# A change to a kernel

A Trainium2 kernel in raw Bass. Each change is traced through the code before it is run; then its result is given, and at the end why.

## The inputs

The reference program's inputs, by name, type and shape:

~~~text
x: float32 [64, 32, 128]
cond_1024: float32 [64, 128]
L0_cond_Wx: float32 [128, 128]
L0_cond_Wh: float32 [128, 128]
L0_cond_b: float32 [128]
L0_ffn_ws1: float32 [128, 128]
L0_ffn_bs1: float32 [128]
L0_ffn_ws2: float32 [128, 128]
L0_ffn_bs2: float32 [128]
L0_ffn_We1: float32 [31, 128, 128]
L0_ffn_Be1: float32 [31, 128]
L0_ffn_We2: float32 [31, 128, 128]
L0_ffn_Be2: float32 [31, 128]
L0_ffn_Wr: float32 [128, 31]
L0_ffn_br: float32 [31]
L1_cond_gate_w: float32 [384, 4]
L1_cond_gate_b: float32 [4]
L1_cond_time_w: float32 [128, 8]
L1_cond_time_b: float32 [8]
L1_cond_ew1: float32 [4, 128, 512]
L1_cond_eb1: float32 [4, 512]
L1_cond_ew2: float32 [4, 512, 128]
L1_cond_eb2: float32 [4, 128]
L1_cond_sw1: float32 [128, 512]
L1_cond_sb1: float32 [512]
L1_cond_sw2: float32 [512, 128]
L1_cond_sb2: float32 [128]
L1_ffn_gate_w: float32 [8, 128]
L1_ffn_w1: float32 [8, 128, 512]
L1_ffn_b1: float32 [8, 512]
L1_ffn_w2: float32 [8, 512, 128]
L1_ffn_b2: float32 [8, 128]
~~~

## The kernel

This version passes the check below. Parts that the changes do not touch are left out, as marked.

~~~python
from contextlib import ExitStack
import concourse.bass as bass
from concourse import mybir
ACT = mybir.ActivationFunctionType
ALU = mybir.AluOpType
AX = mybir.AxisListType.X
F32 = mybir.dt.float32
F32R = mybir.dt.float32r
BF16 = mybir.dt.bfloat16
I32 = mybir.dt.int32
U32 = mybir.dt.uint32
B, T, D = 64, 32, 128
NT = B * T
P = 128
TILES = NT // P
C0 = 512
J0 = NT // C0
C1 = 1024
E0, K0 = 31, 3
N0 = E0 + 1
EC, KC = 4, 2
NC_ = EC + 1
EF, KF = 8, 2
FC = 4
H = FC * P
GW = 32
# ... lines 27 to 30 left out
R_BC = R_B0 + N0
R_BF = R_BC + NC_ * FC
R_YC = R_BF + EF * FC
# ... lines 34 to 36 left out
SQ = 3
T0 = 4 * SQ
N_TOK0 = T0 * P
TR = 256
STR0 = N_TOK0 + TR
M0 = N_TOK0 // TR - 1
DYN0 = (N_TOK0 * K0 - K0) // TR
# ... lines 44 to 49 stand in the diff
N_A = J0 + NA
LAG0 = 3
# ... lines 52 to 58 stand in the diff
    return (0, SQ)[u] if u < 2 else (u + 1) % 2
def columns(e, q):
    a, b = q * C0, (q + 1) * C0
# ... lines 62 to 91 left out
STATIC = EF
# ... lines 93 to 98 left out
KB = 1024
WR = 4
def build(nc, x, cond, Wx, Wh, rb, ws1, bs1, ws2, bs2, We1, Be1, We2, Be2, Wr, br,
          cgw, cgb, ctw, ctb, ew1, eb1, ew2, eb2, sw1, sb1, sw2, sb2, fgw, fw1, fb1, fw2, fb2, out):
    ctx = ExitStack()
    with ctx:
        TOP = 207 * KB
        base = (nc.sbuf_base + 63) // 64 * 64
        ctx.enter_context(nc.sbuf_tensor("arena", [P, TOP // 4], F32))
        def at(name, offset, shape, dt):
            return nc.alloc_sbuf_tensor_at(name, shape, dt, offset=base + offset)
# ... lines 110 to 119 left out
        def sem(name):
            return ctx.enter_context(nc.semaphore(name))
        x_f = at("x_f", 0, [P, NT], F32)
        xrow_a = at("xrow_a", 96 * KB, [P, XR, 2, ROW], F32)
        xrow_b = at("xrow_b", 8 * KB, [P, NTAU - XR, 2, ROW], F32)
        h_f = at("h_f", 8 * KB, [P, NT], F32)
        c_f = at("c_f", 8 * KB, [P, NT], F32)
        w1d = at("w1d", 74 * KB, [P, 2, 2, H], F32R)
        in_hi = at("in_hi", 16 * KB, [P, NT], F32R)
        in_lo = at("in_lo", 24 * KB, [P, NT], F32R)
        hid2h = at("hid2h", 16 * KB, [P, FC, TS], F32R)
# ... lines 131 to 138 stand in the diff
        rawf_b = at("rawf_b", 84 * KB, [P, 2, H], F32)
        yg = at("yg", 109 * KB, [P, 2, C0], F32)
        g0a = at("g0a", 64 * KB, [P, 2, NG0, C0], F32)
        g0c = at("g0c", 8 * KB, [P, 2, 2, C0], F32)
        wc1 = at("wc1", 64 * KB, [P, NC_, 2, H], F32R)
        wc2 = at("wc2", 84 * KB, [P, NC_, 2, H], F32R)
        rawc1 = at("rawc1", 64 * KB, [P, NC_, 2, H], F32)
        rawc2 = at("rawc2", 84 * KB, [P, NC_, 2, H], F32)
# ... lines 147 to 154 stand in the diff
        hid_lo = at("hid_lo", 138 * KB, [P, RING, C0], F32R)
        wf1 = at("wf1", 150 * KB, [P, EF, 2, H], F32R)
        gates_T = at("gates_T", 167 * KB, [GW, NT], F32)
        stage0 = at("stage0", 84 * KB, [P, T0, D], F32)
        xr_a = at("xr_a", 16 * KB, [P, XR0 // 2, 2, D], F32)
# ... lines 160 to 169 stand in the diff
        bsb = at("bsb", 85 * KB, [P, 2, 2, D], F32)
        o2 = at("o2", 88 * KB, [P, TILES, D], F32)
        obias = at("obias", 88 * KB, [P, TILES, D], F32)
# ... lines 173 to 176 left out
        R0 = 90 * KB
# ... lines 178 to 180 left out
        taken = at("taken", R0 + 6 * KB, [P, TILES, GW], BF16)
# ... lines 182 to 184 left out
        take8 = at("take8", R0 + 12 * KB + 512, [P, TILES, 8], F32)
        ssum = at("ssum", R0 + 13 * KB, [P, TILES], F32)
        rsum = at("rsum", R0 + 13 * KB + 64, [P, TILES], F32)
# ... lines 188 to 194 stand in the diff
        cols = sb("cols", [P, ROWS], F32)
        ident = sb("ident", [P, P], F32)
        wx = sb("wx", [D, D], F32)
# ... lines 198 to 229 left out
        slot0 = sb("slot0", [P, T0, E0], F32)
        tops = sb("tops", [P, T0, 8], F32)
        idxy = sb("idxy", [P, T0, K0], I32)
        y_first = sb("y_first", [P, E0], F32)
        y_later = sb("y_later", [P, E0], F32)
        idx0 = sb("idx0", [P, T0, K0], I32)
        g3 = sb("g3", [P, T0, K0], F32)
        kk0 = sb("kk0", [P, M0], F32)
        base0 = sb("base0", [P, E0], F32)
        run0 = sb("run0", [P, E0], F32)
        u_cnt = sb("u_cnt", [P, E0], F32)
        u_m = sb("u_m", [P, E0], F32)
        u_end = sb("u_end", [P, E0], F32)
        u_e = sb("u_e", [1, DYN0], F32)
        u_off = sb("u_off", [1, DYN0], F32)
        u_real = sb("u_real", [1, DYN0], F32)
        tab0 = sb("tab0", [1, 2, DYN0], I32)
# ... lines 247 to 265 left out
        cf = sb("cf", [P, 32], F32)
# ... lines 267 to 281 left out
        ps = ctx.enter_context(nc.psum_tensor("ps", [P, 8, 512], F32))
        bank = lambda n: ps[:, n, :]
# ... lines 284 to 296 left out
        s_w0 = sem("s_w0")
        s_w0b = sem("s_w0b")
        s_wc = sem("s_wc")
        s_wc2 = sem("s_wc2")
        s_b2 = sem("s_b2")
        s_gd = sem("s_gd")
# ... lines 303 to 317 left out
        s_const = sem("s_const")
# ... lines 319 to 331 left out
        s_h = sem("s_h")
        s_inhi = sem("s_inhi")
        s_inlo = sem("s_inlo")
        s_res = sem("s_res")
# ... lines 336 to 339 left out
        s_gates = sem("s_gates")
# ... lines 341 to 354 stand in the diff
        s_sum0 = sem("s_sum0")
        s_back = sem("s_back")
# ... lines 357 to 364 stand in the diff
        s_x1lo = sem("s_x1lo")
        s_wcl = sem("s_wcl")
# ... lines 367 to 400 left out
        s_tab = sem("s_tab")
        s_tr = sem("s_tr")
        s_xhi = sem("s_xhi")
        s_xlo = sem("s_xlo")
        s_m1 = sem("s_m1")
# ... lines 406 to 417 left out
        def xr0(t):
            k = t % XR0
# ... lines 420 to 430 stand in the diff
            return nc.values_load_multi_w_load_instructions(
# ... lines 432 to 440 left out
        def added(eng, t):
            eng.wait_ge(s_sa[t % 2], 16 * 4 * K0 + 32 * (t // 2 + 1))
        def xrow(t):
            return xrow_a[:, t, :, :] if t < XR else xrow_b[:, t - XR, :, :]
        def merge(eng, parts):
            added(eng, NTAU - 1)
            for k in parts:
                eng.dma_start(o1[:, 4 * k:4 * k + 4, :], out_p[:, 4 * k:4 * k + 4, :]).then_inc(s_yst[k], 16)
            for k in parts:
                eng.wait_ge(s_sum, k + 1)
# ... lines 451 to 464 left out
        def _(sp):
# ... lines 466 to 485 left out
            assert len(small) == N_SMALL
# ... lines 487 to 500 stand in the diff
            past = multi(tabf[0:1, :], mybir.EngineType.SP, E0 * STR0)
            def fill(e):
                sp.dma_start(rows0(xd[bass.ds(past[e], TR), :]), zero0[:]).then_inc(s_fill, 16)
# ... lines 504 to 514 left out
            sp.dma_start(gt_d, gates_T[:, SQ * C0:NT]).then_inc(s_gd, 16)
            sp.wait_ge(s_gd, 16)
# ... lines 517 to 621 left out
        def _(pool):
# ... lines 623 to 631 left out
            def link(ins):
                made[0] += 1
                ins.then_inc(s_pk, 1)
                pool.wait_ge(s_pk, made[0])
# ... lines 636 to 647 left out
            link(G.tensor_scalar(base0[:], cf[:, 0:E0], float(STR0), 1.0, ALU.mult, ALU.add))
            link(G.tensor_copy(run0[:], base0[:]))
            link(G.memset(empty9[:], 0.0))
# ... lines 651 to 661 stand in the diff
                for i in range(4 * q, 4 * q + 4):
                    for k in range(K0):
                        G.indirect_dma_start(
# ... lines 665 to 722 stand in the diff
            for i in range(T0):
                for k in range(K0):
                    G.indirect_dma_start(
                        out=ygat[:, i, k, :], out_offset=None, in_=yd,
                        in_offset=bass.IndirectOffsetOnAxis(ap=idxy[:, i, k:k + 1].bitcast(U32), axis=0),
                        bounds_check=NT0 * TR - 1, oob_is_err=False).then_inc(s_gath[i // 4], 16)
            pool.wait_ge(s_back, SQ)
# ... lines 730 to 780 left out
        def _(act):
            A = nc.scalar
            act.dma_start(wx[:], Wx).then_inc(s_rnnw, 16)
            act.dma_start(rb_c[:], rb.unsqueeze(1)).then_inc(s_rnnw, 16)
# ... lines 785 to 789 left out
            def in_high(q):
# ... lines 791 to 804 stand in the diff
                A.activation(h_f[:, t * B:(t + 1) * B], ps[:, t % 2, 0:B], ACT.Tanh,
                             bias=rb_c[:, 0:1]).then_inc(s_h, 1)
# ... lines 807 to 816 stand in the diff
            def item0(n):
                e, q = DENSE[n]
# ... lines 819 to 859 stand in the diff
                else:
# ... lines 861 to 874 stand in the diff
                act.wait_ge(s_x1, SQ + k + 1)
                A.activation(in_hi[:, cut], x_f[:, cut], ACT.Copy).then_inc(s_x1hi, 1)
            x1_hi(0)
            x1_hi(1)
            def tokens_out(g):
                i, n, _ = GROUPS[g]
                act.wait_ge(s_ctp, g + 1)
                A.activation(stage[:, i:i + n, 0:D], bank(3)[:, 0:n * D].rearrange("p (i d) -> p i d", d=D),
                             ACT.Copy).then_inc(s_ctk, 1)
            for u in range(NU):
                e, q, lo, hi = UNITS[u]
                for f in range(FC):
                    n = FC * u + f
                    src = bank(4 + n % 4)[:, lo:hi]
                    bias = cols[:, R_BC + e * FC + f:R_BC + e * FC + f + 1]
# ... lines 890 to 895 left out
                    if not cast_by_vector(u, f):
                        if n >= RING:
                            act.wait_ge(s_y, n - RING + 1)
                        A.activation(hid_hi[:, n % RING, lo:hi], src, ACT.Gelu_apprx_tanh,
                                     bias=bias).then_inc(s_hia, 1)
# ... lines 901 to 979 left out
        def _(dve):
            chain = [0]
            def link(ins):
                chain[0] += 1
                ins.then_inc(s_v, 1)
                dve.wait_ge(s_v, chain[0])
# ... lines 986 to 1049 left out
            def stage_out(q):
                dve.wait_ge(s_htp, q + 1)
                V.tensor_copy(stage0[:, 4 * q:4 * q + 4, :].rearrange("p i d -> p (i d)"),
                              bank(4 + q % 2)).then_inc(s_st0, 1)
            def places0(q):
# ... lines 1055 to 1061 left out
                for i in range(4 * q, 4 * q + 4):
                    V.max(tops[:, i, :], slot0[:, i, :]).then_inc(s_v, 1)
                    chain[0] += 1
                dve.wait_ge(s_v, chain[0])
                V.tensor_scalar(idx0[:, cut, :], tops[:, cut, 0:K0], -1.0, None, ALU.add).then_inc(s_idx, 1)
                V.tensor_tensor(run0[:], run0[:], ranks[:, 4, :], ALU.add).then_inc(s_run, 1)
# ... lines 1068 to 1097 stand in the diff
                dve.wait_ge(s_v, chain[0])
                V.tensor_scalar(idxy[:], tops[:, :, 0:K0], -1.0, None, ALU.add).then_inc(s_idx, 1)
            def gates3(q):
                cut = slice(4 * q, 4 * q + 4)
                link(V.tensor_tensor(which[:], sloty[:, cut, :].unsqueeze(2).broadcast_to([P, 4, K0, E0]),
                                     tops[:, cut, 0:K0].unsqueeze(3).broadcast_to([P, 4, K0, E0]), ALU.is_equal))
                link(V.tensor_tensor(which[:], which[:], gates[:, cut, 0:E0].unsqueeze(2).broadcast_to([P, 4, K0, E0]),
                                     ALU.mult))
# ... lines 1106 to 1116 stand in the diff
                route0(q, 0)
                if q < SQ:
# ... lines 1119 to 1125 left out
                if q == 1:
                    biases_and_modulation()
# ... lines 1128 to 1133 stand in the diff
                k = n - J0
                if n < N_A:
                    dve.wait_ge(s_g0a[k // NG0 % 2], 16 * (k // NG0 // 2 + 1))
# ... lines 1137 to 1151 stand in the diff
                V.tensor_tensor(x_f[:, cut], x_f[:, cut], bank(q), ALU.add).then_inc(s_x1, 1)
            def combine(q, part):
                tiles = range(4 * q + 2 * part, 4 * q + 2 * part + 2)
                dve.wait_ge(s_gath[q], 16 * (4 * K0 + (T0 * K0 if q == 2 else 0)))
                for k in range(K0):
                    for i in tiles:
                        if k == 0:
                            op = V.tensor_scalar(ygat[:, i, 0, :], ygat[:, i, 0, :], g3[:, i, 0:1], None, ALU.mult)
                        else:
                            op = V.scalar_tensor_tensor(ygat[:, i, 0, :], ygat[:, i, k, :], g3[:, i, k:k + 1],
                                                        ygat[:, i, 0, :], ALU.mult, ALU.add)
                        if k < K0 - 1:
                            op.then_inc(s_v, 1)
                            chain[0] += 1
                        else:
# ... lines 1167 to 1195 stand in the diff
                    dve.wait_ge(s_yst[t % 4], 16 * (t // 4))
# ... lines 1197 to 1220 stand in the diff
                dve.wait_ge(s_res, 4)
                if q < SQ:
                    dve.wait_ge(s_back, q + 1)
                else:
                    dve.wait_ge(s_y0, N_ITEMS0)
                V.tensor_tensor(x_f[:, cut], x_f[:, cut], bank(q), ALU.add).then_inc(s_x1, 1)
            def x1_lo(k):
# ... lines 1228 to 1230 left out
                V.tensor_tensor(in_lo[:, cut], x_f[:, cut], in_hi[:, cut].bitcast(F32), ALU.subtract).then_inc(s_x1lo, 1)
# ... lines 1232 to 1428 left out
            dve.wait_ge(s_tab, 5)
            _, expert_of = nc.values_load_multi_w_load_instructions(
# ... lines 1431 to 1437 stand in the diff
                dve.wait_ge(s_exf, t + 1)
# ... lines 1439 to 1447 left out
                V.tensor_tensor(g_f[:, t % 4, :].unsqueeze(2), exf[:, t % 4, :, e], rsum_f[:].unsqueeze(2),
                                ALU.mult).then_inc(s_g, 1)
# ... lines 1450 to 1484 left out
        def _(pe):
            M = nc.tensor
            def mm3(o, wts, src, start=True, stop=True):
                (wa, wb), (va, vb) = wts, src
                M.matmul(o, wa, va, start=start, stop=False, skip_group_check=True)
                M.matmul(o, wa, vb, start=False, stop=False, skip_group_check=True)
                return M.matmul(o, wb, va, start=False, stop=stop, skip_group_check=True)
# ... lines 1492 to 1517 left out
            def gates_turn(q, k):
# ... lines 1519 to 1534 left out
            def ranks0(q):
# ... lines 1536 to 1540 left out
                M.matmul(to[:, 0:4, :], below[:], taken[:, 4 * q:4 * q + 4, 0:E0], start=True, stop=False,
                         skip_group_check=True)
                for i in range(4):
                    op = M.matmul(to[:, i + 1:5, :], ones_b[:],
                                  taken[:, 4 * q + i:4 * q + i + 1, 0:E0].broadcast_to([P, 4 - i, E0]),
                                  start=False, stop=i == 3, skip_group_check=True)
                op.then_inc(s_rk, 1)
            between = {t: [] for t in range(T + 1)}
# ... lines 1549 to 1555 stand in the diff
                between[i // 2].append((x_tile, i))
# ... lines 1557 to 1563 stand in the diff
                    pe.wait_ge(s_cond, 1)
                    prev = cond2[:, 0, :]
                else:
                    pe.wait_ge(s_h, t)
# ... lines 1568 to 1574 stand in the diff
                    work[0](*work[1:])
                if t == 18:
                    pe.wait_ge(s_small, 16 * N_SMALL)
                    M.transpose(ps[:, 6, 128:128 + ROWS], rows[:], ident[0:ROWS, 0:ROWS]).then_inc(s_rowp, 1)
# ... lines 1579 to 1582 left out
            pe.wait_ge(s_h, T)
            logits(3, 3)
            for work in between[T]:
                work[0](*work[1:])
# ... lines 1587 to 1607 stand in the diff
                    pe.wait_ge(s_lg, 4)
                M.matmul(bank(j), be2[:], gates_T[:, j * C0:(j + 1) * C0], start=True, stop=False,
                         skip_group_check=True)
# ... lines 1611 to 1619 left out
            def turn0(t):
                pe.wait_ge(s_ld[t % XR0], 16 * (t // XR0 + 1))
                if t >= 2:
                    pe.wait_ge(s_xlo, t - 1)
# ... lines 1624 to 1626 left out
                op.then_inc(s_tr, 1)
            def first0(t):
                pe.wait_ge(s_xlo, t + 1)
# ... lines 1630 to 1661 stand in the diff
                turn0(t)
            for n in range(N_A - LAG0, N_A):
                second0(n)
            pe.wait_ge(s_tab, 3)
            expert_of0 = multi(tab0[0:1, 1, :], mybir.EngineType.PE, E0)
# ... lines 1667 to 1673 left out
            def back(q):
                pe.wait_ge(s_sum0, 4 * q + 4)
                if q < 2:
                    pe.wait_ge(s_yo, NT0 - 1 + q)
# ... lines 1678 to 1854 left out
def kernel(**inputs):
# ... lines 1856 to 1861 left out
    for name in _INS:
        a = _np.ascontiguousarray(inputs[name])
        arrays[f"in_{name}_dram"] = a
        args.append(nc.dram_tensor(f"in_{name}_dram", a.shape, _mybir.dt.from_np(a.dtype), kind="ExternalInput").ap())
    args.append(nc.dram_tensor("out_0_dram", (B, T, D), F32, kind="ExternalOutput").ap())
# ... lines 1867 to 1869 left out
~~~

## The check

Each version is built for the chip and then run in the instruction-level simulator with its race detector on. The run must end, and the outputs must be finite and agree with the reference within bounds. A version can fail by a data race, a semaphore race, a deadlock, NaN or inf, wrong values, a read of memory that it has not written, or a refusal by the build. The simulator fills memory that was never written with NaN and refuses most reads of bytes that still belong to an earlier tile.

## Change 1, to the kernel above

~~~diff
--- before.py
+++ after.py
@@ -44,6 +44,7 @@
 NT0 = E0 + DYN0
 ROWS0 = E0 * STR0 + TR
 XR0 = 12
+WC_AT = list(range(8, 28, 4)) + list(range(32, 47, 3))
 DENSE = [(0, q) for q in range(J0)] + [(e, SQ) for e in range(1, N0)]
 N_ITEMS0 = len(DENSE)
 NA = 15
@@ -52,7 +53,6 @@
 NG0 = 5
 ORDER = [0, SQ] + list(range(1, SQ))
 N_BLK = N0 // 4
-VB = 4
 Q1 = NT // C0
 SEEN = {0: (0, NT), 1: (0, NT), 2: None, 3: (T_HEAD * B, NT), 4: (0, NT)}
 def y_bank(u):
@@ -131,8 +131,7 @@
         hid2l = at("hid2l", 20 * KB, [P, FC, TS], F32R)
         xs_hl = at("xs_hl", 24 * KB, [P, 3, 2, TS], F32R)
         w1 = at("w1", 32 * KB, [P, 2, N0, D], F32R)
-        w2 = at("w2", 135 * KB, [P, 2, N0, D], F32R)
-        raw1 = at("raw1", 48 * KB, [P, N0, D], F32)
+        raw1 = at("raw1", 135 * KB, [P, N0, D], F32)
         raw2 = at("raw2", 151 * KB, [P, N0, D], F32)
         wf2 = at("wf2", 32 * KB, [P, EF, FC, 2, P], F32R)
         rawf_a = at("rawf_a", 64 * KB, [P, 2, H], F32)
@@ -147,8 +146,6 @@
         b2diag = at("b2diag", 0, [P, TILES, D], F32)
         xtok = at("xtok", 114 * KB, [P, 2, 4, D], F32)
         hid0 = at("hid0", 109 * KB, [P, 3, C0], F32)
-        hid_hi0 = at("hid_hi0", 115 * KB, [P, 4, C0], F32R)
-        hid_lo0 = at("hid_lo0", 123 * KB, [P, 3, C0], F32R)
         yg0 = at("yg0", 129 * KB, [P, 3, C0], F32)
         hid = at("hid", 118 * KB, [P, 4, C0], F32)
         hid_hi = at("hid_hi", 126 * KB, [P, RING, C0], F32R)
@@ -160,10 +157,8 @@
         xr_b = at("xr_b", 24 * KB, [P, XR0 // 2, 2, D], F32)
         yr = at("yr", 167 * KB, [P, 4, 2, D], F32)
         hr = at("hr", 171 * KB, [P, 3, TR], F32)
-        xs0 = at("xs0", 175 * KB, [P, 3, 2, TR], F32R)
-        hr_hi = at("hr_hi", 181 * KB, [P, 3, TR], F32R)
-        hr_lo = at("hr_lo", 184 * KB, [P, 3, TR], F32R)
-        w1d0 = at("w1d0", 187 * KB, [P, 2, 2, D], F32R)
+        xs0 = at("xs0", 175 * KB, [P, 3, TR], F32)
+        w1d0 = at("w1d0", 187 * KB, [P, 2, D], F32)
         zero0 = at("zero0", 189 * KB, [P, 2, D], F32)
         ygat = at("ygat", 168 * KB, [P, T0, K0, D], F32)
         ysb = at("ysb", 82 * KB, [P, 3, 2, D], F32)
@@ -188,7 +183,7 @@
         u_cmp = at("u_cmp", R0 + 2 * KB, [P, E0, E0], F32)
         u_past = at("u_past", R0 + 7 * KB, [1, DYN0, E0], F32)
         u_pm = at("u_pm", R0 + 9 * KB + 512, [1, DYN0, E0], F32)
-        sloty = at("sloty", R0 + 7 * KB, [P, T0, E0], F32)
+        sloty = at("sloty", R0 + 12 * KB, [P, T0, E0], F32)
         later = at("later", R0 + 9 * KB + 512, [P, T0, E0], F32)
         which = at("which", R0 + 2 * KB, [P, 4, K0, E0], F32)
         rows = sb("rows", [ROWS, P], F32)
@@ -341,14 +336,13 @@
         s_gTp = sem("s_gTp")
         s_gT = sem("s_gT")
         s_v = sem("s_v")
-        s_whi = [sem(f"s_whi{k}") for k in range(2)]
-        s_wlv = [sem(f"s_wlv{k}") for k in range(2)]
-        s_wlp = [sem(f"s_wlp{k}") for k in range(2)]
+        s_whi = sem("s_whi")
+        s_wlo = sem("s_wlo")
+        s_wch = sem("s_wch")
         s_htp = sem("s_htp")
         s_st0 = sem("s_st0")
         s_w1d0 = sem("s_w1dz")
         s_thi = sem("s_thi")
-        s_tlo = sem("s_tlo")
         s_ty = sem("s_ty")
         s_yo = sem("s_yo")
         s_g3 = sem("s_g3")
@@ -357,8 +351,6 @@
         s_z0 = sem("s_z0")
         s_hid0 = sem("s_hid0")
         s_hg0 = sem("s_hg0")
-        s_hi0 = sem("s_hi0")
-        s_lo0 = sem("s_lo0")
         s_y0 = sem("s_y0")
         s_x1 = sem("s_x1")
         s_x1hi = sem("s_x1hi")
@@ -420,11 +412,6 @@
             return (xr_a, xr_b)[k // (XR0 // 2)][:, k % (XR0 // 2), :, :]
         def z_bank(n):
             return 4 + (n if n < N_A else n - N_A) % 4
-        def low_of(eng, layer, e):
-            if e // 4 < VB:
-                eng.wait_ge(s_wlv[layer], e // 4 + 1)
-            else:
-                eng.wait_ge(s_wlp[layer], e // 4 - VB + 1)
         def rows0(r):
             return r.rearrange("(p a) d -> p a d", a=2)
         def multi(row, engine, most):
@@ -487,14 +474,10 @@
             for dst, src in small:
                 sp.dma_start(dst, src).then_inc(s_small, 16)
             half = N0 // 2
-            for first, raw, routed, shared in ((True, raw1, We1, ws1), (True, raw2, We2, ws2),
-                                               (False, raw1, We1, ws1), (False, raw2, We2, ws2)):
-                if first:
-                    sp.dma_start(raw[:, 0, :], shared).then_inc(s_w0, 16)
-                    sp.dma_start(raw[:, 1:half, :], routed[0:half - 1].rearrange("e k f -> k e f")).then_inc(s_w0, 16)
-                else:
-                    sp.dma_start(raw[:, half:N0, :],
-                                 routed[half - 1:E0].rearrange("e k f -> k e f")).then_inc(s_w0b, 16)
+            for raw, routed, shared, landed in ((raw1, We1, ws1, s_w0), (raw2, We2, ws2, s_w0b)):
+                sp.dma_start(raw[:, 0, :], shared).then_inc(landed, 16)
+                sp.dma_start(raw[:, 1:half, :], routed[0:half - 1].rearrange("e k f -> k e f")).then_inc(landed, 16)
+                sp.dma_start(raw[:, half:N0, :], routed[half - 1:E0].rearrange("e k f -> k e f")).then_inc(landed, 16)
             sp.wait_ge(s_away, 2)
             sp.dma_start(rows0(xd[E0 * STR0:ROWS0, :]), zero0[:]).then_inc(s_fill, 16)
             sp.wait_ge(s_tab, 1)
@@ -651,11 +634,6 @@
             G.memset(empty9[:, :, D:D + 1].bitcast(I32), AWAY).then_inc(s_away, 1)
             pool.wait_ge(s_xp, TILES)
             G.memset(zero0[:], 0.0).then_inc(s_away, 1)
-            def in_low(q):
-                cut = slice(q * C0, (q + 1) * C0)
-                pool.wait_ge(s_inhi, q + 1)
-                G.tensor_tensor(in_lo[:, cut], h_f[:, cut], in_hi[:, cut].bitcast(F32),
-                                ALU.subtract).then_inc(s_inlo, 1)
             def scatter0(q):
                 pool.wait_ge(s_idx, q + 1)
                 pool.wait_ge(s_st0, q + 1)
@@ -665,58 +643,29 @@
                             out=xd, out_offset=bass.IndirectOffsetOnAxis(ap=idx0[:, i, k:k + 1].bitcast(U32), axis=0),
                             in_=stage0[:, i, :], in_offset=None, bounds_check=ROWS0 - 1, oob_is_err=False
                         ).then_inc(s_disp, 16)
-            in_low(0)
-            scatter0(0)
-            in_low(1)
-            in_low(2)
-            scatter0(1)
-            in_low(3)
-            scatter0(2)
-            for b in range(VB, N_BLK):
-                for layer, (w, raw) in enumerate(((w1, raw1), (w2, raw2))):
-                    pool.wait_ge(s_whi[layer], b + 1)
-                    cut = slice(4 * b, 4 * b + 4)
-                    G.tensor_tensor(w[:, 1, cut, :], raw[:, cut, :], w[:, 0, cut, :].bitcast(F32),
-                                    ALU.subtract).then_inc(s_wlp[layer], 1)
-            for q in range(4):
+            def residual(q):
                 cut = slice(q * C0, (q + 1) * C0)
-                pool.wait_ge(*((s_x1, q + 1) if q < SQ else (s_h, T)))
                 G.tensor_tensor(x_f[:, cut], x_f[:, cut], h_f[:, cut], ALU.add).then_inc(s_res, 1)
-            def split_c(w, raws, e):
-                raw = raws[:, e, 1, :]
-                link(G.tensor_copy(w[:, e, 0, :], raw))
-                G.tensor_tensor(w[:, e, 1, :], raw, w[:, e, 0, :].bitcast(F32), ALU.subtract).then_inc(s_wcl, 1)
-            pool.wait_ge(s_tab, 3)
-            shape = [P, T0, E0]
-            link(G.tensor_tensor(y_later[:], u_end[:], u_m[:], ALU.subtract))
-            link(G.tensor_tensor(y_later[:], y_later[:], cf[:, 0:E0], ALU.subtract))
-            link(G.tensor_scalar(y_later[:], y_later[:], float(TR), float(TR * (E0 - 1)), ALU.mult, ALU.add))
-            link(G.tensor_scalar(y_first[:], cf[:, 0:E0], float(TR), 1.0, ALU.mult, ALU.add))
-            link(G.tensor_tensor(sloty[:], slot0[:], base0[:].unsqueeze(1).broadcast_to(shape), ALU.subtract))
-            link(G.tensor_scalar(later[:], sloty[:], float(TR), None, ALU.is_ge))
-            link(G.tensor_tensor(later[:], later[:], y_later[:].unsqueeze(1).broadcast_to(shape), ALU.mult))
-            link(G.tensor_tensor(sloty[:], sloty[:], later[:], ALU.add))
-            link(G.tensor_tensor(sloty[:], sloty[:], y_first[:].unsqueeze(1).broadcast_to(shape), ALU.add))
-            G.tensor_tensor(sloty[:], sloty[:], taken[:, 0:T0, 0:E0], ALU.mult).then_inc(s_const, 1)
-            pool.wait_ge(s_wc, 32)
-            for e in range(NC_):
-                split_c(wc1, rawc1, e)
-            pool.wait_ge(s_wc2, 16 * NC_)
+            pool.wait_ge(s_h, 9)
+            residual(0)
+            for q in range(SQ):
+                scatter0(q)
+            for q in range(1, 4):
+                if q < SQ:
+                    pool.wait_ge(s_x1, q + 1)
+                residual(q)
             pool.wait_ge(s_tab, 3)
             expert_of0 = multi(tab0[0:1, 1, :], mybir.EngineType.Pool, E0)
             pool.wait_ge(s_cols, 1)
+            pool.wait_ge(s_w0, 48)
             for j in range(DYN0):
                 t = E0 + j
-                if j == 0:
-                    low_of(pool, 0, N0 - 1)
                 if j >= 2:
                     pool.wait_ge(s_m1, t - 1)
                     pool.wait_ge(s_thi, t - 1)
-                G.tensor_copy(w1d0[:, j % 2, :, :], w1[:, :, bass.ds(expert_of0[j], 1), :].rearrange(
-                    "p o e f -> p (o e) f").bitcast(F32)).then_inc(s_w1d0, 1)
+                G.tensor_copy(w1d0[:, j % 2, :], raw1[:, bass.ds(expert_of0[j], 1), :].rearrange("p e f -> p (e f)")
+                              ).then_inc(s_w1d0, 1)
                 G.tensor_copy(b1d0[:, j % 2:j % 2 + 1], cols[:, bass.ds(expert_of0[j], 1)]).then_inc(s_w1d0, 1)
-                if j % 2 and j // 2 < NC_:
-                    split_c(wc2, rawc2, j // 2)
             for k in range(4):
                 pool.wait_ge(s_yst[k], 16 * (NT0 // 4))
             pool.wait_ge(s_idx, SQ + 1)
@@ -791,14 +740,11 @@
                 cut = slice(q * C0, (q + 1) * C0)
                 act.wait_ge(s_h, 8 * q + 8)
                 A.activation(in_hi[:, cut], h_f[:, cut], ACT.Copy).then_inc(s_inhi, 1)
-            def w_high(b, layer):
-                act.wait_ge(s_w0, 64)
-                if b >= N_BLK // 2:
-                    act.wait_ge(s_w0b, 32)
+            def w_high(b):
+                act.wait_ge(s_w0, 48)
                 cut = slice(4 * b, 4 * b + 4)
-                A.activation((w1, w2)[layer][:, 0, cut, :], (raw1, raw2)[layer][:, cut, :], ACT.Copy).then_inc(s_whi[layer], 1)
-            blocks = [(b, layer) for b in range(N_BLK) for layer in range(2)]
-            slots = (16, 18, 19, 20, 22, 23, 24, 26, 27, 28, 30)
+                A.activation(w1[:, 0, cut, :], raw1[:, cut, :], ACT.Copy).then_inc(s_whi, 1)
+            slots = (18, 19, 20, 22, 24, 26, 27, 28)
             act.wait_ge(s_rnnw, 64)
             for t in range(T):
                 act.wait_ge(s_step, t + 1)
@@ -807,10 +753,8 @@
                 if t % 8 == 5 and t > 8:
                     q = t // 8 - 1
                     route_exp(q, slice(4 * q, 4 * q + 4), E0, q + 1)
-                if t % 8 == 1 and t > 8:
-                    in_high(t // 8 - 1)
                 if t in slots:
-                    w_high(*blocks[slots.index(t)])
+                    w_high(slots.index(t))
             in_high(3)
             route_exp(3, slice(12, 16), E0, 4)
             act.wait_ge(s_cols, 1)
@@ -819,41 +763,21 @@
                 act.wait_ge(s_z0, n + 1)
                 if n >= 3:
                     if n - 3 < J0:
-                        act.wait_ge(s_lo0, n - 2)
+                        act.wait_ge(s_y0, n - 2)
                     else:
                         act.wait_ge(s_hg0, n - 2 - J0)
                 A.activation(hid0[:, n % 3, :], bank(z_bank(n)), ACT.Gelu,
                              bias=cols[:, R_B0 + e:R_B0 + e + 1]).then_inc(s_hid0, 1)
-            def hi0(n):
-                if n < J0:
-                    act.wait_ge(s_hid0, n + 1)
-                    src = hid0[:, n % 3, :]
-                else:
-                    act.wait_ge(s_hg0, n + 1 - J0)
-                    src = yg0[:, n % 3, :]
-                if n >= 4:
-                    act.wait_ge(s_y0, n - 3)
-                A.activation(hid_hi0[:, n % 4, :], src, ACT.Copy).then_inc(s_hi0, 1)
-            def items0(a, b):
-                for n in range(a, b):
-                    item0(n)
-                    if n > a:
-                        hi0(n - 1)
-                    if n < len(blocks) - len(slots):
-                        w_high(*blocks[len(slots) + n])
-                hi0(b - 1)
-            items0(0, N_A)
-            def x_high(t):
-                act.wait_ge(s_tr, t + 1)
-                if t >= 3:
-                    act.wait_ge(s_m1, t - 2)
-                A.activation(xs0[:, t % 3, 0, :], bank(4 + t % 2)[:, 0:TR],
-                             ACT.Copy).then_inc(s_xhi, 1)
-            act.wait_ge(s_gd, 16)
-            x_high(0)
-            x_high(1)
+            for n in range(N_A):
+                item0(n)
+            def wc_high(k):
+                w, raw, e = (wc1, rawc1, k) if k < NC_ else (wc2, rawc2, k - NC_)
+                if k < NC_:
+                    act.wait_ge(s_wc, 32)
+                else:
+                    act.wait_ge(s_wc2, 16 * NC_)
+                A.activation(w[:, e, 0, :], raw[:, e, 1, :], ACT.Copy).then_inc(s_wch, 1)
             for t in range(NT0):
-                src = bank(6 + t % 2)[:, 0:TR]
                 act.wait_ge(s_m1, t + 1)
                 if t < E0:
                     bias = cols[:, R_B0 + 1 + t:R_B0 + 2 + t]
@@ -861,14 +785,12 @@
                     act.wait_ge(s_w1d0, 2 * (t - E0) + 2)
                     bias = b1d0[:, (t - E0) % 2:(t - E0) % 2 + 1]
                 if t >= 3:
-                    act.wait_ge(s_tlo, t - 2)
-                A.activation(hr[:, t % 3, :], src, ACT.Gelu, bias=bias)
-                if t >= 3:
                     act.wait_ge(s_ty, t - 2)
-                A.activation(hr_hi[:, t % 3, :], src, ACT.Gelu, bias=bias).then_inc(s_thi, 1)
-                if t + 2 < NT0:
-                    x_high(t + 2)
-            items0(N_A, N_ITEMS0)
+                A.activation(hr[:, t % 3, :], bank(6 + t % 2)[:, 0:TR], ACT.Gelu, bias=bias).then_inc(s_thi, 1)
+                if t in WC_AT:
+                    wc_high(WC_AT.index(t))
+            for n in range(N_A, N_ITEMS0):
+                item0(n)
             def x1_hi(k):
                 q = ORDER[k]
                 cut = slice(q * C0, (q + 1) * C0)
@@ -1068,30 +990,54 @@
                 dve.wait_ge(s_run, q + 1)
             def pads():
                 V.tensor_scalar(tabf[:], run0[0:1, :], -1.0, None, ALU.add).then_inc(s_tab, 1)
-            def tables0():
-                link(V.tensor_tensor(u_cnt[:], run0[:], base0[:], ALU.subtract))
-                link(V.tensor_tensor(u_cmp[:, :, 0:M0], u_cnt[:].unsqueeze(2).broadcast_to([P, E0, M0]),
-                                     kk0[:].unsqueeze(1).broadcast_to([P, E0, M0]), ALU.is_gt))
-                link(V.tensor_reduce(u_m[:], u_cmp[:, :, 0:M0], AX, ALU.add))
-                link(V.tensor_tensor(u_cmp[:], cf[:, 0:E0].unsqueeze(2).broadcast_to([P, E0, E0]),
-                                     cf[:, 0:E0].unsqueeze(1).broadcast_to([P, E0, E0]), ALU.is_ge))
-                link(V.tensor_tensor(u_cmp[:], u_cmp[:], u_m[:].unsqueeze(1).broadcast_to([P, E0, E0]), ALU.mult))
-                link(V.tensor_reduce(u_end[:], u_cmp[:], AX, ALU.add))
-                link(V.tensor_tensor(u_past[:], cf[0:1, 0:DYN0].unsqueeze(2).broadcast_to([1, DYN0, E0]),
-                                     u_end[0:1, :].unsqueeze(1).broadcast_to([1, DYN0, E0]), ALU.is_ge))
-                link(V.tensor_reduce(u_e[:], u_past[:], AX, ALU.add))
-                link(V.tensor_tensor(u_pm[:], u_past[:], u_m[0:1, :].unsqueeze(1).broadcast_to([1, DYN0, E0]), ALU.mult))
-                link(V.tensor_reduce(u_off[:], u_pm[:], AX, ALU.add))
-                link(V.tensor_tensor(u_off[:], cf[0:1, 1:DYN0 + 1], u_off[:], ALU.subtract))
-                link(V.tensor_scalar(u_off[:], u_off[:], float(M0), float(TR), ALU.min, ALU.mult))
-                link(V.tensor_scalar(u_real[:], u_e[:], float(E0), None, ALU.is_lt))
-                link(V.tensor_tensor(u_off[:], u_off[:], u_real[:], ALU.mult))
-                V.scalar_tensor_tensor(tab0[:, 0, :], u_e[:], float(STR0), u_off[:], ALU.mult,
-                                       ALU.add).then_inc(s_tab, 1)
-                V.tensor_scalar(tab0[:, 1, :], u_e[:], float(E0 - 1), 1.0, ALU.min, ALU.add).then_inc(s_tab, 1)
-                dve.wait_ge(s_tab, 3)
+            def tables0(part):
+                if part == 0:
+                    link(V.tensor_tensor(u_cnt[:], run0[:], base0[:], ALU.subtract))
+                    link(V.tensor_tensor(u_cmp[:, :, 0:M0], u_cnt[:].unsqueeze(2).broadcast_to([P, E0, M0]),
+                                         kk0[:].unsqueeze(1).broadcast_to([P, E0, M0]), ALU.is_gt))
+                    link(V.tensor_reduce(u_m[:], u_cmp[:, :, 0:M0], AX, ALU.add))
+                elif part == 1:
+                    link(V.tensor_tensor(u_cmp[:], cf[:, 0:E0].unsqueeze(2).broadcast_to([P, E0, E0]),
+                                         cf[:, 0:E0].unsqueeze(1).broadcast_to([P, E0, E0]), ALU.is_ge))
+                elif part == 2:
+                    link(V.tensor_tensor(u_cmp[:], u_cmp[:], u_m[:].unsqueeze(1).broadcast_to([P, E0, E0]),
+                                         ALU.mult))
+                elif part == 3:
+                    link(V.tensor_reduce(u_end[:], u_cmp[:], AX, ALU.add))
+                elif part == 4:
+                    link(V.tensor_tensor(u_past[:], cf[0:1, 0:DYN0].unsqueeze(2).broadcast_to([1, DYN0, E0]),
+                                         u_end[0:1, :].unsqueeze(1).broadcast_to([1, DYN0, E0]), ALU.is_ge))
+                    link(V.tensor_reduce(u_e[:], u_past[:], AX, ALU.add))
+                elif part == 5:
+                    link(V.tensor_tensor(u_pm[:], u_past[:], u_m[0:1, :].unsqueeze(1).broadcast_to([1, DYN0, E0]),
+                                         ALU.mult))
+                    link(V.tensor_reduce(u_off[:], u_pm[:], AX, ALU.add))
+                else:
+                    link(V.tensor_tensor(u_off[:], cf[0:1, 1:DYN0 + 1], u_off[:], ALU.subtract))
+                    link(V.tensor_scalar(u_off[:], u_off[:], float(M0), float(TR), ALU.min, ALU.mult))
+                    link(V.tensor_scalar(u_real[:], u_e[:], float(E0), None, ALU.is_lt))
+                    link(V.tensor_tensor(u_off[:], u_off[:], u_real[:], ALU.mult))
+                    V.scalar_tensor_tensor(tab0[:, 0, :], u_e[:], float(STR0), u_off[:], ALU.mult,
+                                           ALU.add).then_inc(s_tab, 1)
+                    V.tensor_scalar(tab0[:, 1, :], u_e[:], float(E0 - 1), 1.0, ALU.min, ALU.add).then_inc(s_tab, 1)
+                    dve.wait_ge(s_tab, 3)
+            def rows_of_results(part):
+                shape = [P, T0, E0]
+                if part == 0:
+                    link(V.tensor_tensor(y_later[:], u_end[:], u_m[:], ALU.subtract))
+                    link(V.tensor_tensor(y_later[:], y_later[:], cf[:, 0:E0], ALU.subtract))
+                    link(V.tensor_scalar(y_later[:], y_later[:], float(TR), float(TR * (E0 - 1)), ALU.mult, ALU.add))
+                    link(V.tensor_scalar(y_first[:], cf[:, 0:E0], float(TR), 1.0, ALU.mult, ALU.add))
+                elif part == 1:
+                    link(V.tensor_tensor(sloty[:], slot0[:], base0[:].unsqueeze(1).broadcast_to(shape), ALU.subtract))
+                    link(V.scalar_tensor_tensor(later[:], sloty[:], float(TR),
+                                                y_later[:].unsqueeze(1).broadcast_to(shape), ALU.is_ge, ALU.mult))
+                elif part == 2:
+                    link(V.tensor_tensor(sloty[:], sloty[:], later[:], ALU.add))
+                    link(V.tensor_tensor(sloty[:], sloty[:], y_first[:].unsqueeze(1).broadcast_to(shape), ALU.add))
+                else:
+                    link(V.tensor_tensor(sloty[:], sloty[:], taken[:, 0:T0, 0:E0], ALU.mult))
             def results0():
-                dve.wait_ge(s_const, 8)
                 for i in range(T0):
                     V.max(tops[:, i, :], sloty[:, i, :]).then_inc(s_v, 1)
                     chain[0] += 1
@@ -1106,11 +1052,10 @@
                 V.tensor_reduce(g3[:, cut, :], which[:], AX, ALU.add).then_inc(s_g3, 1)
                 dve.wait_ge(s_g3, q + 1)
             def w_low(b):
-                for layer, (w, raw) in enumerate(((w1, raw1), (w2, raw2))):
-                    dve.wait_ge(s_whi[layer], b + 1)
-                    cut = slice(4 * b, 4 * b + 4)
-                    V.tensor_tensor(w[:, 1, cut, :], raw[:, cut, :], w[:, 0, cut, :].bitcast(F32),
-                                    ALU.subtract).then_inc(s_wlv[layer], 1)
+                dve.wait_ge(s_whi, b + 1)
+                cut = slice(4 * b, 4 * b + 4)
+                V.tensor_tensor(w1[:, 1, cut, :], raw1[:, cut, :], w1[:, 0, cut, :].bitcast(F32),
+                                ALU.subtract).then_inc(s_wlo, 1)
             dve.wait_ge(s_const, 7)
             for q in range(4):
                 dve.wait_ge(s_h, 8 * q + 8)
@@ -1128,6 +1073,10 @@
                     dve.wait_ge(s_cols, 1)
                 if q == 2:
                     w_low(0)
+                    w_low(1)
+            cut = slice(SQ * C0, NT)
+            dve.wait_ge(s_inhi, 1)
+            V.tensor_tensor(in_lo[:, cut], h_f[:, cut], in_hi[:, cut].bitcast(F32), ALU.subtract).then_inc(s_inlo, 1)
             gates_T_out(3)
             def hg0(n):
                 dve.wait_ge(s_hid0, n + 1)
@@ -1137,15 +1086,8 @@
                 else:
                     dve.wait_ge(s_g0a[(k - NA) // 2 % 2], 16 * ((k - NA) // 4 + 3 - (k - NA) // 2 % 2))
                 if n >= 3 + J0:
-                    dve.wait_ge(s_lo0, n - 2)
+                    dve.wait_ge(s_y0, n - 2)
                 V.tensor_tensor(yg0[:, n % 3, :], hid0[:, n % 3, :], dense_gate(n), ALU.mult).then_inc(s_hg0, 1)
-            def lo0(n):
-                dve.wait_ge(s_hi0, n + 1)
-                if n >= 3:
-                    dve.wait_ge(s_y0, n - 2)
-                src = hid0[:, n % 3, :] if n < J0 else yg0[:, n % 3, :]
-                V.tensor_tensor(hid_lo0[:, n % 3, :], src, hid_hi0[:, n % 4, :].bitcast(F32),
-                                ALU.subtract).then_inc(s_lo0, 1)
             def shared_out(q):
                 cut = slice(q * C0, (q + 1) * C0)
                 dve.wait_ge(s_y0, q + 1)
@@ -1167,29 +1109,29 @@
                             op.then_inc(s_sum0, 1)
                     if k < K0 - 1:
                         dve.wait_ge(s_v, chain[0])
-            def items0(a, b):
-                for n in range(a, b):
-                    if n >= J0:
-                        hg0(n)
-                    if n > a:
-                        lo0(n - 1)
-                    if n == 1:
-                        w_low(1)
-                        tables0()
-                    if n == 3:
-                        w_low(2)
-                    if n == 5:
-                        w_low(3)
-                    if 8 <= n < 8 + SQ:
-                        shared_out(n - 8)
-                    if n in (N_ITEMS0 - 3, N_ITEMS0 - 1):
-                        combine(0, (n - N_ITEMS0 + 3) // 2)
-                lo0(b - 1)
-            items0(0, N_A)
-            def x_low(t):
-                dve.wait_ge(s_xhi, t + 1)
-                V.tensor_tensor(xs0[:, t % 3, 1, :], bank(4 + t % 2)[:, 0:TR],
-                                xs0[:, t % 3, 0, :].bitcast(F32), ALU.subtract).then_inc(s_xlo, 1)
+            for n in range(N_A):
+                if n >= J0:
+                    hg0(n)
+                if n < J0 or n in (5, 7):
+                    w_low(2 + n if n < J0 else 6 + (n - 5) // 2)
+                if n < 7:
+                    tables0(n)
+                elif n < 11:
+                    rows_of_results(n - 7)
+                elif n == 11:
+                    results0()
+                elif n < 12 + SQ:
+                    shared_out(n - 12)
+            def x_out(t):
+                dve.wait_ge(s_tr, t + 1)
+                if t >= 3:
+                    dve.wait_ge(s_m1, t - 2)
+                V.tensor_copy(xs0[:, t % 3, :], bank(4 + t % 2)[:, 0:TR]).then_inc(s_xlo, 1)
+            def wc_low(k):
+                w, raw, e = (wc1, rawc1, k) if k < NC_ else (wc2, rawc2, k - NC_)
+                dve.wait_ge(s_wch, k + 1)
+                V.tensor_tensor(w[:, e, 1, :], raw[:, e, 1, :], w[:, e, 0, :].bitcast(F32),
+                                ALU.subtract).then_inc(s_wcl, 1)
             def y_out(t):
                 dve.wait_ge(s_ty, t + 1)
                 if t >= 4:
@@ -1197,24 +1139,21 @@
                 V.tensor_copy(yr[:, t % 4, :, :].rearrange("p a d -> p (a d)"), bank(t % 2)[:, 0:TR]
                               ).then_inc(s_yo, 1)
             dve.wait_ge(s_gd, 16)
-            x_low(0)
-            x_low(1)
+            x_out(0)
+            x_out(1)
             for t in range(NT0 + 2):
-                if t < NT0:
-                    dve.wait_ge(s_thi, t + 1)
-                    if t >= 3:
-                        dve.wait_ge(s_ty, t - 2)
-                    V.tensor_tensor(hr_lo[:, t % 3, :], hr[:, t % 3, :], hr_hi[:, t % 3, :].bitcast(F32),
-                                    ALU.subtract).then_inc(s_tlo, 1)
                 if t >= 2:
                     y_out(t - 2)
                 if t + 2 < NT0:
-                    x_low(t + 2)
-                if t == 18:
-                    results0()
-                if t in (20, 21, 22):
-                    gates3(t - 20)
-            items0(N_A, N_ITEMS0)
+                    x_out(t + 2)
+                if t in (4, 6, 8):
+                    gates3(t // 2 - 2)
+                if t - 1 in WC_AT:
+                    wc_low(WC_AT.index(t - 1))
+            for n in range(N_A, N_ITEMS0):
+                hg0(n)
+                if n >= N_ITEMS0 - 2:
+                    combine(0, n - N_ITEMS0 + 2)
             def x1(k):
                 q = ORDER[k]
                 cut = slice(q * C0, (q + 1) * C0)
@@ -1431,7 +1370,7 @@
                 tab[0:1, 1, 0:DYN], engines=[mybir.EngineType.DVE], min_val=0, max_val=EF - 1,
                 skip_runtime_bounds_check_because="tables() holds every value below its limit")
             def split_x(t):
-                dve.wait_ge(s_xhi, NT0 + t + 1)
+                dve.wait_ge(s_xhi, t + 1)
                 V.tensor_tensor(xs_hl[:, t % 3, 1, :], bank(t % 2)[:, 0:TS], xs_hl[:, t % 3, 0, :].bitcast(F32),
                                 ALU.subtract).then_inc(s_xlo, 1)
             def gate_f(t):
@@ -1549,7 +1488,7 @@
             for q in range(SQ):
                 for half in range(2):
                     between[8 * q + 10 + half].append((rows_turn, q, half))
-                between[8 * q + 14].append((ranks0, q))
+                between[8 * q + 15].append((ranks0, q))
             for k in range(3):
                 between[28 + 2 * k - k // 2].append((logits, 3, k))
             for i in range(2, TILES):
@@ -1557,7 +1496,7 @@
             for k in range(4):
                 for q in range(3):
                     between[8 * q + 8 + k // 2].append((logits, q, k))
-                    between[min(T, 8 * q + (16 if k == 0 else 19 + k))].append((gates_turn, q, k))
+                    between[min(T, 8 * q + 19 + k)].append((gates_turn, q, k))
             x_part(0)
             for t in range(T):
                 if t == 0:
@@ -1568,7 +1507,7 @@
                     prev = h_f[:, (t - 1) * B:t * B]
                 M.matmul(ps[:, t % 2, 0:B], wh[:], prev, start=False, stop=True).then_inc(s_step, 1)
                 if t + 1 < T:
-                    M.matmul(ps[:, (t + 1) % 2, P:2 * P], wx[:], x_f[:, 0:P], start=True, stop=True,
+                    M.matmul(ps[:, (t + 1) % 2, P:2 * P], wx[:], ident[:], start=True, stop=True,
                              skip_group_check=True)
                     x_part(t + 1)
                 for work in between[t]:
@@ -1587,21 +1526,29 @@
             def item0(n):
                 e, q = DENSE[n]
                 cut = slice(q * C0, (q + 1) * C0)
-                low_of(pe, 0, e)
                 if n < J0:
-                    pe.wait_ge(s_inlo, n + 1)
                     pe.wait_ge(*((s_st0, SQ), (s_st0, SQ), (s_mod, 1), (s_run, SQ))[n])
-                elif n < N_A or n >= N_A + 4:
+                    pe.wait_ge(s_w0, 48)
+                    M.matmul(bank(z_bank(n)), raw1[:, 0, :], h_f[:, cut], start=True, stop=True).then_inc(s_z0, 1)
+                    return
+                if n < N_A or n >= N_A + 4:
                     pe.wait_ge(s_hid0, n - 3)
                 else:
                     pe.wait_ge(*((s_xlo, NT0 - 1), (s_xlo, NT0), (s_thi, NT0 - 1), (s_thi, NT0))[n - N_A])
+                pe.wait_ge(s_inlo, 1)
+                pe.wait_ge(s_wlo, e // 4 + 1)
                 mm3(bank(z_bank(n)), (w1[:, 0, e, :], w1[:, 1, e, :]), (in_hi[:, cut], in_lo[:, cut])).then_inc(s_z0, 1)
             def second0(n):
                 e, q = DENSE[n]
-                low_of(pe, 1, e)
-                pe.wait_ge(s_lo0, n + 1)
-                mm3(bank(q), (w2[:, 0, e, :], w2[:, 1, e, :]), (hid_hi0[:, n % 4, :], hid_lo0[:, n % 3, :]),
-                    start=False, stop=q < SQ).then_inc(s_y0, 1)
+                if n < J0:
+                    pe.wait_ge(s_w0b, 48)
+                    pe.wait_ge(s_hid0, n + 1)
+                    src = hid0[:, n % 3, :]
+                else:
+                    pe.wait_ge(s_hg0, n - J0 + 1)
+                    src = yg0[:, n % 3, :]
+                M.matmul(bank(q), raw2[:, e, :], src, start=False, stop=q < SQ, skip_group_check=True
+                         ).then_inc(s_y0, 1)
             def open0(j):
                 pe.wait_ge(s_gT, 4 if j == 3 else j + 1)
                 if j == 2:
@@ -1630,32 +1577,23 @@
                 if t >= 2:
                     pe.wait_ge(s_thi, t - 1)
                 if t < E0:
-                    low_of(pe, 0, t + 1)
-                    wts = w1[:, 0, t + 1, :], w1[:, 1, t + 1, :]
+                    wts = raw1[:, t + 1, :]
                 else:
                     j = t - E0
                     pe.wait_ge(s_w1d0, 2 * j + 2)
-                    wts = w1d0[:, j % 2, 0, :], w1d0[:, j % 2, 1, :]
-                mm3(bank(6 + t % 2)[:, 0:TR], wts,
-                    (xs0[:, t % 3, 0, :], xs0[:, t % 3, 1, :])).then_inc(s_m1, 1)
+                    wts = w1d0[:, j % 2, :]
+                M.matmul(bank(6 + t % 2)[:, 0:TR], wts, xs0[:, t % 3, :], start=True, stop=True).then_inc(s_m1, 1)
             def out0(t):
-                if t < E0:
-                    low_of(pe, 1, t + 1)
-                    e = slice(t + 1, t + 2)
-                else:
-                    e = bass.ds(expert_of0[t - E0], 1)
-                pe.wait_ge(s_tlo, t + 1)
+                e = slice(t + 1, t + 2) if t < E0 else bass.ds(expert_of0[t - E0], 1)
+                pe.wait_ge(s_thi, t + 1)
                 if t < 2:
                     pe.wait_ge(s_x1, t + 1)
                 else:
                     pe.wait_ge(s_yo, t - 1)
-                high, low = (w2[:, k, e, :].rearrange("p e f -> p (e f)") for k in range(2))
                 for a in range(2):
-                    s = slice(a * P, (a + 1) * P)
-                    o = bank(t % 2)[:, s]
-                    M.matmul(o, hr_hi[:, t % 3, s], high, start=True, stop=False, skip_group_check=True)
-                    M.matmul(o, hr_hi[:, t % 3, s], low, start=False, stop=False, skip_group_check=True)
-                    op = M.matmul(o, hr_lo[:, t % 3, s], high, start=False, stop=True, skip_group_check=True)
+                    op = M.matmul(bank(t % 2)[:, a * P:(a + 1) * P], hr[:, t % 3, a * P:(a + 1) * P],
+                                  raw2[:, e, :].rearrange("p e f -> p (e f)"), start=True, stop=True,
+                                  skip_group_check=True)
                 op.then_inc(s_ty, 1)
             pe.wait_ge(s_hid0, N_A)
             for t in range(2):
~~~

### Trace

1. Diff in order.
   - Constants: `WC_AT` added, `VB` removed.
   - Buffers: `w2`, `hid_hi0`, `hid_lo0`, `hr_hi`, `hr_lo` removed. `raw1` moves to 135 KB, `xs0` and `w1d0` become single F32, `sloty` moves to R0+12 KB.
   - Semaphores: `s_whi` becomes single; `s_wlo`, `s_wch` added; `s_wlv`, `s_wlp`, `s_tlo`, `s_hi0`, `s_lo0` removed; `low_of` removed.
   - SP: three loads per raw buffer, on `s_w0` and `s_w0b`.
   - Pool: `in_low`, the low splits, the `sloty` work and `split_c` removed; `residual(0)` runs early; `w1d0` is copied from `raw1`.
   - ACT: eight `w_high` slots, `hi0` and `x_high` removed, `wc_high` added, one Gelu per tile.
   - DVE: `tables0` in parts, `rows_of_results`, `w_low`, `in_lo` for q=3, `x_out`, `wc_low`.
   - PE: `ranks0` and `gates_turn` a little later, filler matmul on `ident`, F32 matmuls on `raw1`, `raw2`, `hid0`, `yg0`, `hr`.

2. Space for `raw1`. It is 32·128·4 = 16 KB, so 135..151 KB. `yg0` is 129..135 and `raw2` 151..167, so they abut. `w1` keeps 32..64, and its low half no longer shares bytes with `raw1`. `hid_hi` (126..138) and `hid_lo` (138..150) belong to the later expert stage. The `raw1` readers end through `s_m1`, `s_w1d0` and `s_wlo`, all waited on by PE before that stage. Closed.

3. `sloty` at 102 KB, 12·31·4 = 1488 bytes, covers `take8`, `ssum` and `rsum`. Could those still be live? `rows_of_results` first runs at n=8 on DVE, after its four routing turns. The lines that read those three are left out; nothing printed reads them after the routing. `u_past` and `u_pm` end at R0+11.6 KB, below `sloty`. Nothing found.

4. Weight loads. Each semaphore gets three DMAs, total 48, and every printed wait asks for the full 48. The Trainium skill's DMA page says only the full count means that data has landed; 48 is the full count here. Closed.

5. `hid0` ring, depth 3. ACT item 3 overwrites slot 0 after `act.wait_ge(s_y0, n - 2)`, value 1, so `second0(0)` has read it. Item 7 waits `s_hg0` 1, the gate of item 4, the former user of slot 1. `hg0(7)` waits `s_y0` 5, so `second0(4)` is done with `yg0[1]`. `hg0(19)` waits 17, covering `second0(16)`. No cycle appears: PE's `item0(7)` needs `s_hid0` 4, which needs `s_y0` 1 from the first lag turn.

6. `w_low`. ACT raises `s_whi` at t = 18, 19, 20, 22, 24, 26, 27, 28. DVE runs blocks 0, 1 at q==2, blocks 2..5 at n=0..3, then 6 and 7 at n=5, 7. PE's `item0(4)`, e=1, waits `s_wlo` 1; the last, e=31, waits 8. Counts meet.

7. `in_hi` and `in_lo` are now written from `h_f` only for q=3, under `s_inhi` 1 and `s_inlo` 1. PE items n ≥ 4 have q = SQ = 3, and items n < 4 read `h_f` with `raw1` instead. Nothing unwritten is read.

8. Dynamic tiles. `x_out(t)` waits `s_tr` t+1 and, from t=3, `s_m1` t-2, so `xs0` slot reuse is closed. ACT lost its `s_gd` wait, while `hr` (171..174 KB) lies over `gates_T` (167..175). ACT writes `hr` after `s_m1` 1, PE's `first0(0)` waits `s_xlo` 1, and DVE raises that after `dve.wait_ge(s_gd, 16)`. Closed by that chain.

9. `hr` slot: ACT waits `s_ty` t-2 from t=3, so `out0(t-3)` has finished. PE waits `s_thi` t+1. `w1d0` slots wait `s_m1` and `s_thi` t-1. The F32 operands are legal for TensorE with output to PSUM.

10. `WC_AT` has 5 + 5 = 10 entries, last 44, and NT0 = 31+17 = 48, so `wc_high` and `wc_low` each run ten times, in the old order, and `s_wcl` still ends at 10. DVE's `wc_low` waits `s_wch` k+1. The SP lines for `s_wc` and `s_wc2` are left out.

11. `tables0` part 6 at n=6 gives `s_tab` 3; Pool's wait follows. `results0` at n=11 follows all four `rows_of_results` parts on the same queue, each linked by `s_v`, so removing `s_const` 8 is covered. `gates3` at t=4, 6, 8 follows `results0`.

12. `residual`. Formerly each Pool turn for q<3 waited `(s_x1, q + 1)`, so the add into `x_f[:, cut]` followed DVE's `shared_out(q)`. Now q=0 has only `pool.wait_ge(s_h, 9)`. Readers of columns 0..511 in the recurrence: `x_part(0..7)` precede step 8's matmul on PE, and `s_h` 9 follows that; the filler no longer reads `x_f`. That side closes. q=1 and q=2 keep `s_x1` 2 and 3; q=3 has no `shared_out`.

13. Does anything order `residual(0)` against `shared_out(0)`? The latter, at n=12, does `dve.wait_ge(s_y0, q + 1)` and then reads and writes `x_f[:, cut]`, incrementing `s_x1`. The definition is whole across the diff and the next line, and has no wait on `s_res`. The `s_res` wait printed is `dve.wait_ge(s_res, 4)`, in the later `x1`. Both instructions read and write `x_f` columns 0..511.

14. Search for an indirect chain from Pool. After `residual(0)` Pool raises `s_res`, then `s_disp` by the scatter DMAs, and `s_w1d0` only after `residual(3)`. `s_y0` 1 comes from `second0(0)`, whose waits are `s_w0b` and `s_hid0`; `item0(0)` waits `s_st0` and `s_w0`. `hg0` waits `s_hid0` and `s_g0a`, raised by loads for gates. The Pool link through `s_inlo` is gone, as is `s_const` 8. Earlier Pool signals (`s_const` 7, `s_away`) precede `residual(0)`. The SP lines between the fills and the gate loads are left out; nothing printed routes `s_disp` into `s_g0a`. The Trainium skill's big-picture page says engines are independent and ordered only by semaphores. So the pair is unordered, though in time Pool would run far ahead.

15. PE timing moves: `ranks0(q)` at 8q+15, `gates_turn(q,0)` at min(32, 8q+19), ahead of k=1. Order within a q is unchanged and no new wait arises in printed lines.

16. Weighing. Rings, counts and landings close. The standing fault is `x_f[:, 0:512]`, added to by Pool and by VectorE with no semaphore between. A detector by happens-before would report it on every schedule; only a left-out chain through SP would save it. The forecast is a data race.

Verdict before the run: it fails with a data race (chance of passing: 32 in 100).

### Result

The version failed with a data race.

~~~text
RaceCondition: Single-core race (core 0)
READ(x_f_49) without proper synchronization with prior op WRITE(x_f_49) which is Pool instruction #30, but this READ is only synchronized with Pool instructions through #29.
Prior Instruction I-1318 :  PL TensorTensor wait:S[s_h]>=9 out=[dt.float32@x_f_49_set:[[2048, 128], [1, 512]]] in=[dt.float32@x_f_49_set:[[2048, 128], [1, 512]], dt.float32@h_f_52_set:[[2048, 128], [1, 512]]] op=AluOpType.add  update:S[s_res]++1
Current Instruction I-3803 : DVE TensorTensor wait:S[s_y0]>=1 out=[dt.float32@x_f_49_set:[[2048, 128], [1, 512]]] in=[dt.float32@x_f_49_set:[[2048, 128], [1, 512]], dt.float32@ps_set:[[4096, 128], [1, 512]]] op=AluOpType.add  update:S[s_x1]++1
~~~

## Trying a fix

Steps 12 to 14 found this fault. Pool #30, I-1318 with `s_h` 9, is `residual(0)`; I-3803 with `s_y0` 1 is `shared_out(0)`. DVE must first wait for `s_res` 1. `residual(1)` and `residual(2)` still follow `s_x1`, and column block 3 has no `shared_out`.

~~~diff
--- before.py
+++ after.py
@@ -1090,4 +1090,6 @@
                 V.tensor_tensor(yg0[:, n % 3, :], hid0[:, n % 3, :], dense_gate(n), ALU.mult).then_inc(s_hg0, 1)
             def shared_out(q):
+                if q == 0:
+                    dve.wait_ge(s_res, 1)
                 cut = slice(q * C0, (q + 1) * C0)
                 dve.wait_ge(s_y0, q + 1)
~~~

The wait puts `residual(0)` before the VectorE read and write. No cycle arises: `residual(0)` needs only `s_h` 9 and earlier Pool work, and the later increments of `s_res` follow `s_x1` 2, hence this wait. The remaining risk is a fault the first one hid: `sloty` at 102 KB under the `rawc2` loads, or the earlier write of `w1d0`, both resting on left-out lines. That keeps the chance moderate. Chance of passing: 71 in 100.

The patched version passed the check.

The pass confirms that an order between `residual(0)` and `shared_out(0)` was what was missing, and it clears the forecast's two risks, which rested on left-out lines; the patched version was not run on a chip. The patch cures the fault and keeps the whole change, but VectorE may now stand at that turn for Pool's add. Giving `residual(0)` a wait for `s_x1` 1 would also order the pair, but would hold the scatters behind it.

## Why change 1 failed

The deciding rule, from the Trainium skill's overview, is that engines are ordered only by semaphores and that unsynchronized access to one memory is a real hazard. Before the change, Pool's `(s_x1, q + 1)` wait put its add for q=0 after `shared_out(0)`; the change drops that order. A chip could lose one of the two adds if they overlapped; Pool probably runs far ahead, so harm is unlikely but not excluded.

The trace in hindsight. Steps 12 to 14 decided it, and the message settles step 14's doubt about the left-out SP lines: no chain through them ordered the pair.

Step 3 is false in "`rows_of_results` first runs at n=8": the call `rows_of_results(n - 7)` runs part 0 at n=7. Its conclusion is not affected, because `sloty` is first written by part 1, at n=8.

Step 2 is false in "all waited on by PE": PE itself raises `s_m1`, and the printed waits on it are those of Pool, ACT and DVE. It also passes over `item0(0)` to `item0(3)`, which read `raw1` under `s_z0`.

Step 3's doubt about `take8`, `ssum` and `rsum`, and step 10's about `s_wc` and `s_wc2`, rested on left-out lines; the patched version keeps those lines and passes.

To carry over. When a read-modify-write moves ahead of another engine's update of the same columns, check that something, such as a wait on the moved instruction's semaphore or a chain of waits through other engines, now puts the other engine's update after it; the old wait ordered only the opposite direction.
